# A change to a kernel

A Trainium2 kernel in raw Bass. Each change is traced through the code before it is run; then its result is given, and at the end why.

## The inputs

The reference program's inputs, by name, type and shape:

~~~text
x: float32 [3125, 32]
src: int32 [100000]
dst: int32 [100000]
edge_attr_2: float32 [100000, 2]
edge_attr_3: float32 [100000, 3]
edge_weight: float32 [100000]
node_vec1: float32 [3125, 1]
L0_gnn_w1: float32 [1, 64]
L0_gnn_b1: float32 [64]
L0_gnn_w2: float32 [64, 384]
L0_gnn_b2: float32 [384]
L1_gnn_stn1_w: float32 [125, 1, 64]
L1_gnn_stn1_b: float32 [64]
L1_gnn_stn2_w: float32 [125, 64, 64]
L1_gnn_stn2_b: float32 [64]
L1_gnn_stn3_w: float32 [64, 64]
L1_gnn_stn3_b: float32 [64]
L1_gnn_stn4_w: float32 [64, 3]
L1_gnn_stn4_b: float32 [3]
L1_gnn_conv_w: float32 [125, 32, 32]
L1_gnn_conv_b: float32 [32]
L2_gnn_weight: float32 [9, 32, 32]
L2_gnn_root_w: float32 [32, 32]
L2_gnn_root_b: float32 [32]
L3_gnn_W: float32 [32, 32]
L3_gnn_b: float32 [32]
~~~

## The kernel

This version passes the check below. Parts that the changes do not touch are left out, as marked.

~~~python
from contextlib import ExitStack
from math import pi, sqrt
import concourse.bass as bass
from concourse import mybir
F32 = mybir.dt.float32
BF16 = mybir.dt.bfloat16
FP16 = mybir.dt.float16
I32 = mybir.dt.int32
ALU = mybir.AluOpType
ACT = mybir.ActivationFunctionType
AX = mybir.AxisListType
P = 125
N = 3125
E = 100000
T = E // P
NT = N // P
C = 32
GMAX = 8
QW = 782
HW = QW // 2
NP4 = 4 * QW
KN = 125
KR = 100
LB = 100
# ... lines 25 to 35 left out
def build(nc, A, out):
    with ExitStack() as ctx:
        def sb(name, shape, dt=F32):
            return ctx.enter_context(nc.sbuf_tensor(name, shape, dt))
        def sem(name):
# ... lines 41 to 52 stand in the diff
        dstf = sb("dstf", [P, T])
        src_q, src_r = sb("src_q", [P, T]), sb("src_r", [P, T])
        dst_q, dst_r = sb("dst_q", [P, T]), sb("dst_r", [P, T])
        idx2 = sb("idx2", [P, T, 2], I32)
        idxk = sb("idxk", [P, T], I32)
        idx1s = sb("idx1s", [P, T], I32)
        idx1d = sb("idx1d", [P, T], I32)
        att3 = sb("att3", [P, T, 3])
        basis = sb("basis", [P, T * 9])
        unit = basis[:, 0:T * 5].rearrange("p (t k) -> p t k", k=5)
        basis8 = basis[:, 0:T * 8].rearrange("p (t k) -> p t k", k=8)
        basis9 = basis[:, :].rearrange("p (t k) -> p t k", k=9)
        ident = sb("ident", [128, 128])
        iota_h = sb("iota_h", [P, QW], FP16)
        quads = sb("quads", [P, GMAX, 4, C])
        zeros = sb("zeros", [P, 392], BF16)
        nodeT = sb("nodeT", [65, NP4])
# ... lines 70 to 75 stand in the diff
        work = sb("work", [128, WORK])
        ps = ctx.enter_context(nc.psum_tensor("ps", [128, 8, 512], F32))
        at = [0]
        def carve(parts, shape, dt=F32):
# ... lines 80 to 93 left out
        def bc(ap, shape):
            return ap.broadcast_to(shape)
        at[0] = 0
        stage_i = carve(LB, [2, NB, P], I32)
        iota_i = carve(P, [QW], I32)
# ... lines 99 to 106 stand in the diff
                    sp.dma_start(stage_i[:, k], A[a].rearrange("(b r p) -> r b p", r=LB, p=P)).then_inc(s["index"], 16)
                sp.dma_start(stage3, A["edge_attr_3"].rearrange("(b r p) c -> r b (p c)", r=LB, p=P)).then_inc(s["load"], 16)
                sp.dma_start(X[:, :, :], A["x"].rearrange("(j p) c -> p j c", p=P)).then_inc(s["load"], 16)
# ... lines 110 to 115 stand in the diff
                gp.iota(quads_i, [[1, 4], [0, C]], base=0, channel_multiplier=0).then_inc(s["const"], 1)
                gp.memset(ident[:, :], 0.0).then_inc(s["const"], 1)
                gp.wait_ge(s["const"], 3)
                gp.affine_select(out=ident[:, :], in_=ident[:, :], compare_op=ALU.not_equal, fill=1.0,
                                 base=0, pattern=[[-1, 128]], channel_multiplier=1).then_inc(s["const"], 1)
            @block.tensor
            def _(pe):
                pe.wait_ge(s["const"], 4)
                pe.wait_ge(s["float"], 1)
                for k in range(5):
                    if k == 2:
                        pe.wait_ge(s["load"], 80)
                    if k >= 4:
                        pe.wait_ge(s["copied"], k - 3)
                    for b in range(NB):
                        src = stage_f[:, k, b, :] if k < 2 else stage3[:, b, k - 2::3]
                        mm = pe.transpose(ps[0:P, 2 * (k % 4) + b // 4, (b % 4) * LB:(b % 4 + 1) * LB], src, ident[0:LB, 0:LB])
# ... lines 133 to 138 stand in the diff
                v.tensor_copy(iota_h[:, :], iota_i)
                v.tensor_copy(quads[:, :, :, :], bc(quads_i[:, None], [P, GMAX, 4, C]))
                v.memset(zeros[:, :], 0.0)
                for k in range(5):
                    v.wait_ge(s["turned"], k + 1)
                    src = ps[0:P, 2 * (k % 4):2 * (k % 4) + 2, 0:4 * LB]
                    to = (srcf[:, :], dstf[:, :], att3[:, :, 0], att3[:, :, 1], att3[:, :, 2])[k]
                    v.tensor_copy(to.rearrange("p (a b) -> p a b", a=2), src).then_inc(s["copied"], 1)
                v.wait_ge(s["copied"], 5)
                n = 0
                for f, q, r, i in ((srcf, src_q, src_r, idx1s), (dstf, dst_q, dst_r, idx1d)):
                    v.tensor_copy(i[:, :], f[:, :])
                    v.tensor_scalar(q[:, :], f[:, :], float(QW), None, ALU.is_ge).then_inc(s["quad"], 1)
                    for m in (2, 3):
                        n += 1
                        v.wait_ge(s["quad"], n)
                        v.scalar_tensor_tensor(q[:, :], f[:, :], float(m * QW), q[:, :], ALU.is_ge, ALU.add).then_inc(s["quad"], 1)
# ... lines 156 to 187 stand in the diff
                ins.then_inc(s, 1)
                cnt[0] += 1
                v.wait_ge(s, cnt[0])
            pos, i0, fr, b01, kn = spline_tmp
# ... lines 192 to 210 left out
        def two_step(eng, pairs, first, second, lead):
# ... lines 212 to 231 left out
        def zero_edge_sems(sp):
            for k in edge_sems.values():
                sp.sem_clear(k)
        def edge_phase(name, G, gathers, F, extra, quad, rest, more):
            at[0] = keep
            PAIRS = T // G // 2
# ... lines 238 to 256 left out
            with nc.Block() as block:
# ... lines 258 to 309 left out
                def _(a):
                    def round_parts(x, i):
                        a.wait_ge(s[f"message{x}"], i + 1)
                        a.activation(part[:, x, 0], msg[:, x], ACT.Copy).then_inc(s[f"high{x}"], 1)
                        a.wait_ge(s[f"residual{x}"], i + 1)
                        a.activation(part[:, x, 1], res, ACT.Copy).then_inc(s[f"middle{x}"], 1)
                    first = env.get("a_first")
                    two_step(a, PAIRS, first and (lambda x, i: first(a, x, i)), round_parts, 2)
                @block.tensor
                def _(pe):
# ... lines 320 to 332 left out
                    for b in range(2 * nacc):
                        mm = pe.matmul(ps[:, b, 0:HW], zeros[:, 0:128], zeros[:, 0:HW], start=True, stop=False, skip_group_check=True)
                        if b < 2:
                            mm.then_inc(s[f"scattered{b}"], 1)
                    first = env.get("pe_first")
# ... lines 338 to 342 left out
                    def _(sp):
                        env["sp"](sp)
        def unit_to_rows(eng, bank, dst, row):
            for q in range(4):
                for h in range(2):
                    c0 = q * QW + h * HW
                    o = eng(dst[row:row + 32, c0:c0 + HW], ps[32 * q:32 * q + 32, bank + h, 0:HW])
            return o
        def turn_to_nodes(pe, table, bank):
            for j in range(NT):
                mm = pe.transpose(ps[0:P, bank + j // 16, (j % 16) * 32:(j % 16) * 32 + 32], table[0:32, j * P:(j + 1) * P],
                                  ident[0:32, 0:32])
            return mm
        def nodes_of(bank):
            return ps[0:P, bank:bank + 2, :].rearrange("p b (j c) -> p (b j) c", c=32)[:, 0:NT, :]
        def turn_to_features(pe, nodes):
            for j in range(NT):
                mm = pe.transpose(ps[0:32, j // 4, (j % 4) * P:(j % 4 + 1) * P], nodes[:, j, :], ident[0:P, 0:P])
            return mm
        def copy_features(v, dst):
# ... lines 363 to 374 stand in the diff
            prods = carve(P, [2, G, 8, F])
            def message(v, env, x, i):
                g = 2 * i + x
                weights = basis8[:, bass.ds(g * G, G), :]
# ... lines 379 to 393 left out
        def elu(s, table, rows, bias):
            low = carve(rows, [NP4])
            def sca(a, start):
# ... lines 397 to 400 left out
            def vec(v, start):
                v.wait_ge(s, start + 1)
                v.tensor_scalar(low, table[0:rows, :], 0.0, None, ALU.min).then_inc(s, 1)
                v.wait_ge(s, start + 3)
                v.tensor_scalar(table[0:rows, :], table[0:rows, :], 0.0, None, ALU.max).then_inc(s, 1)
# ... lines 406 to 457 stand in the diff
                    sp.dma_start(wbig.rearrange("i (k o) -> i k o", k=KN), weight.rearrange("k i o -> i k o")).then_inc(s["weight"], 16)
                    with sp.Fori(0, NT) as j:
                        for h in range(2):
# ... lines 461 to 470 stand in the diff
                        pe.sem_inc(s[e], 3)
                    pe.wait_ge(s["weight"], 16)
                    with pe.Fori(0, NT) as j:
                        pe.wait_ge(s["tile"], j + 1)
                        for c, (k0, a, b) in enumerate(chunks):
                            pe.wait_ge(s[outs[(c - BANKS) % 2]], j * (per // 2) + ((c - BANKS) // 2 + 4))
                            pe.matmul(ps[0:P, c % BANKS, 0:(b - a) * F], hj, wbig[:, (25 * k0 + a) * F:(25 * k0 + b) * F],
                                      start=True, stop=True, skip_group_check=True).then_inc(s["product"], 1)
                def copy_out(eng, copy, e, j, first):
                    free = 0
# ... lines 481 to 495 stand in the diff
                    copy = lambda o, i: a.activation(o, i, ACT.Copy)
                    copy(hj, nodeT[0:F, 0:P]).then_inc(s["tile"], 1)
                    copy_out(a, copy, 0, 0, True)
                    with a.Fori(1, NT) as j:
                        a.wait_ge(s["product"], j * per)
                        copy(hj, nodeT[0:F, bass.ds(j * P, P)]).then_inc(s["tile"], 1)
                        copy_out(a, copy, 0, j, False)
                @block.vector
                def _(v):
                    if more_v:
                        more_v(v)
                    copy = lambda o, i: v.tensor_copy(o, i)
                    copy_out(v, copy, 1, 0, True)
# ... lines 509 to 521 stand in the diff
            elu3_a, elu3_v = elu(s["h3"], h3, 64, wbias[:, 2:3])
# ... lines 523 to 533 stand in the diff
                unit_to_rows(lambda o, i: a.activation(o, i, ACT.Copy), 0, nodeT, 0).then_inc(s["sum0"], 1)
                elu_a(a, 1)
                a.wait_ge(s["product"], 1)
                a.activation(h3[0:64, :].rearrange("p (b n) -> p b n", b=8), ps[0:64, :, 0:HW], ACT.Copy).then_inc(s["h3"], 1)
                elu3_a(a, 1)
            @block.tensor
            def _(pe):
                pe.wait_ge(s["load"], 48)
                pe.wait_ge(s["elu"], 6)
                for b in range(8):
                    mm = pe.matmul(ps[0:64, b, 0:HW], w3, nodeT[0:64, b * HW:(b + 1) * HW], start=True, stop=True)
# ... lines 545 to 547 left out
                for j in range(NT):
                    mm = pe.matmul(ps[0:P, 0, 3 * j:3 * j + 3], h3[:, j * P:(j + 1) * P], w4, start=True, stop=True)
                mm.then_inc(s["t"], 1)
            @block.vector
            def _(v):
                v.memset(h3[64:65, :], 1.0).then_inc(s["ones"], 1)
                unit_to_rows(lambda o, i: v.tensor_copy(o, i), 2, nodeT, 32).then_inc(s["sum1"], 1)
                v.wait_ge(s["sum0"], 1)
                v.wait_ge(s["sum1"], 1)
                v.tensor_tensor(nodeT[0:64, :], nodeT[0:64, :], rdegT[:, :], ALU.mult).then_inc(s["elu"], 1)
# ... lines 558 to 564 stand in the diff
        G0 = 4
        hid = carve(65, [2, G0 * P])
        wrow = carve(64, [2, G0 * P])
        keep = at[0]
# ... lines 569 to 575 stand in the diff
                sp.dma_start(w2all[0:64, :], A["L0_gnn_w2"]).then_inc(s["weights"], 16)
# ... lines 577 to 585 stand in the diff
                a.wait_ge(s["unit"], 5)
                a.activation(square, norm2, ACT.Sqrt).then_inc(s["root"], 1)
# ... lines 588 to 595 stand in the diff
                for k in (1, 2):
                    n += 1
                    v.wait_ge(s["unit"], n)
                    v.tensor_tensor(square, att3[:, :, k], att3[:, :, k], ALU.mult).then_inc(s["unit"], 1)
                    n += 1
                    v.wait_ge(s["unit"], n)
                    v.tensor_tensor(norm2, norm2, square, ALU.add).then_inc(s["unit"], 1)
# ... lines 603 to 620 left out
        def layer0(env):
# ... lines 622 to 659 left out
            def message(v, env, x, i):
# ... lines 661 to 663 left out
                def done(ins):
                    ins.then_inc(s["products"], 1)
                    n[0] += 1
                    v.wait_ge(s["products"], g * per + n[0])
# ... lines 668 to 694 left out
                v.tensor_copy(hx[:, :, :, 0:3], hu)
                v.tensor_tensor(c3, bc(qu[:, :, :, None], [P, G, 8, 3]), bc(r[:, :, None, 0:3], [P, G, 8, 3]), ALU.mult)
                done(v.tensor_copy(hx[:, :, :, 3:5], hu[:, :, :, 0:2]))
                v.tensor_tensor(c1, bc(r[:, :, None, 1:4], [P, G, 8, 3]), hx[:, :, :, 2:5], ALU.mult)
# ... lines 699 to 720 stand in the diff
                zero_edge_sems(sp)
            @block.scalar
            def _(a):
                unit_to_rows(lambda o, i: a.activation(o, i, ACT.Copy), 0, nodeT, 0).then_inc(s["sum"], 1)
                sca_norm(a)
            @block.tensor
            def _(pe):
                pe.wait_ge(s["sum"], 1)
# ... lines 729 to 735 stand in the diff
                unit_to_rows(lambda o, i: v.tensor_copy(o, i), 2, degT, 0).then_inc(s["deg"], 1)
                v.wait_ge(s["turned"], 2)
                v.tensor_copy(deg_d[:, :], nodes_of(6)[:, :, 0])
                v.tensor_tensor(X[:, :, :], X[:, :, :], nodes_of(4), ALU.add).then_inc(s["turned"], 1)
                v.wait_ge(s["turned"], 3)
                vec_norm(v)
                v.tensor_scalar(att3[:, :, :], att3[:, :, :], 0.0, 1.0, ALU.max, ALU.min).then_inc(s["spline"], 1)
                v.wait_ge(s["spline"], 1)
# ... lines 744 to 750 stand in the diff
        cb = carve(P, [C])
        wl2 = carve(33, [320])
        zl = carve(P, [NT, 288])
        root = carve(P, [NT, C])
        stage2 = carve(LB, [NB, P * 2])
# ... lines 756 to 762 stand in the diff
            def _(sp):
                zero_edge_sems(sp)
                sp.dma_start(stage2, A["edge_attr_2"].rearrange("(b r p) c -> r b (p c)", r=LB, p=P)).then_inc(s["load"], 16)
# ... lines 766 to 774 left out
            def _(a):
                unit_to_rows(lambda o, i: a.activation(o, i, ACT.Copy), 0, nodeT, 0).then_inc(s["sum"], 1)
                sca_norm(a)
            @block.tensor
# ... lines 779 to 785 stand in the diff
                for j in range(NT):
                    if j >= 8:
                        pe.wait_ge(s["copied"], j - 7)
                    pe.matmul(ps[0:P, j % 8, 0:320], nodeT[0:33, j * P:(j + 1) * P], wl2, start=True, stop=True).then_inc(s["product"], 1)
                pe.wait_ge(s["copied"], NT)
                for k in range(2):
                    for b in range(NB):
                        mm = pe.transpose(ps[0:P, 2 * k + b // 4, (b % 4) * LB:(b % 4 + 1) * LB], stage2[:, b, k::2], ident[0:LB, 0:LB])
# ... lines 794 to 797 left out
                v.tensor_tensor(nodeT[0:32, :], nodeT[0:32, :], rdegT[0:32, :], ALU.mult).then_inc(s["mean"], 1)
                v.wait_ge(s["load"], 80)
                v.tensor_tensor(X[:, :, :], X[:, :, :], bc(cb[:, None, :], [P, NT, C]), ALU.add).then_inc(s["added"], 1)
                v.wait_ge(s["added"], 1)
                v.wait_ge(s["turned"], 1)
                v.tensor_tensor(X[:, :, :], X[:, :, :], nodes_of(4), ALU.add).then_inc(s["added"], 1)
# ... lines 804 to 812 left out
                    v.tensor_copy(zl[:, j, :], ps[0:P, j % 8, 0:288]).then_inc(s["copied"], 1)
# ... lines 814 to 832 left out
        def nine_kernels(env):
            msg, s, G, rows = env["msg"], env["s"], env["G"], env["rows"]["z"]
# ... lines 835 to 845 left out
        keep = 0
        edge_phase("e4", 8, (("z", zl2_tab, idx1s[:, :], 1, 288),), 32, None, dst_q, dst_r, nine_kernels)
        at[0] = 0
        mask = carve(P, [NT])
# ... lines 850 to 856 stand in the diff
                zero_edge_sems(sp)
                sp.dma_start(mask, A["node_vec1"]).then_inc(s["load"], 16)
                sp.wait_ge(s["table"], 1)
                sp.dma_start(y3_tab.rearrange("(j p) c -> p j c", p=P), y3).then_inc(s["stored"], 16)
                sp.wait_ge(s["stored"], 16)
            @block.scalar
            def _(a):
                unit_to_rows(lambda o, i: a.activation(o, i, ACT.Copy), 0, nodeT, 0).then_inc(s["sum"], 1)
                a.wait_ge(s["dis"], 1)
                a.activation(dis_m, dis, ACT.Sqrt).then_inc(s["root"], 1)
                sca_norm(a)
            @block.tensor
            def _(pe):
                pe.wait_ge(s["sum"], 1)
                turn_to_nodes(pe, nodeT, 4).then_inc(s["turned"], 1)
            @block.vector
            def _(v):
                v.tensor_scalar(dis, deg_s[:, :], 1.0, None, ALU.max).then_inc(s["dis"], 1)
                v.tensor_scalar(rd, deg_d[:, :], 1.0, None, ALU.max).then_inc(s["rd"], 1)
                v.tensor_tensor(X[:, :, :], X[:, :, :], H[:, :, :], ALU.add).then_inc(s["added"], 1)
# ... lines 877 to 886 left out
                v.wait_ge(s["turned"], 1)
                v.tensor_tensor(H[:, :, :], nodes_of(4), bc(rd[:, :, None], [P, NT, C]), ALU.mult).then_inc(s["added"], 1)
                v.wait_ge(s["added"], 2)
# ... lines 890 to 896 stand in the diff
                v.wait_ge(s["dis"], 4)
                v.tensor_copy(y3[:, :, 32], dis)
                v.tensor_copy(y3[:, :, 33], dis_m)
                v.tensor_tensor(y3[:, :, 0:32], H[:, :, :], bc(dis_m[:, :, None], [P, NT, C]), ALU.mult).then_inc(s["table"], 1)
        def plain(env):
            G = env["G"]
# ... lines 903 to 907 left out
        at[0] = 0
        dis2, dis_2, num, den, zero = (carve(P, [NT]) for _ in range(5))
# ... lines 910 to 915 left out
            def _(sp):
                sp.dma_start(wl3, A["L3_gnn_W"]).then_inc(s["load"], 16)
                sp.dma_start(b3, A["L3_gnn_b"].rearrange("(a n) -> a n", a=1).broadcast_to([P, C])).then_inc(s["load"], 16)
                sp.wait_ge(s["out"], 3)
                sp.dma_start(out.rearrange("(j p) c -> p j c", p=P), X[:, :, :]).then_inc(s["stored"], 16)
                sp.wait_ge(s["stored"], 16)
            @block.scalar
            def _(a):
                unit_to_rows(lambda o, i: a.activation(o, i, ACT.Copy), 0, nodeT, 0).then_inc(s["sum"], 1)
                a.wait_ge(s["step"], 1)
                a.activation(dis_2, dis2, ACT.Sqrt).then_inc(s["root"], 1)
# ... lines 927 to 943 left out
                def done(ins):
                    ins.then_inc(s["step"], 1)
                    n[0] += 1
                    v.wait_ge(s["step"], n[0])
# ... lines 948 to 997 left out
~~~

## The check

Each version is built for the chip and then run in the instruction-level simulator with its race detector on. The run must end, and the outputs must be finite and agree with the reference within bounds. A version can fail by a data race, a semaphore race, a deadlock, NaN or inf, wrong values, a read of memory that it has not written, or a refusal by the build. The simulator fills memory that was never written with NaN and refuses most reads of bytes that still belong to an earlier tile. The race detector takes semaphore waits and drains, with what follows from them, as order. Queue order serves between TensorE's matmuls and transposes, except in the row-tile case below; on another engine it does not order a compute instruction's write after an earlier compute instruction's read, whatever the distance. It also counts as data races, when nothing orders them, two engines on one PSUM bank and 32-partition quadrant, reads included; two matmuls from different row tiles of one tiling mode into one bank and quadrant; and two Pool instructions in which different Q7 cores both read or both write the same 16 partitions, the cores being counted from each operand's start partition. A wait on an engine's compute instruction covers its earlier compute instructions. Most reads of SBUF or PSUM bytes last written under another tensor's name are refused, padding included.

## Change 1, to the kernel above

~~~diff
--- before.py
+++ after.py
@@ -41,12 +41,13 @@
             return ctx.enter_context(nc.semaphore(name))
         def dram(name, shape, dt=F32):
             return nc.dram_tensor(name, shape, dt, kind="Internal").ap()
-        h0_tab = dram("h0_tab", (N, C))
-        z2_tab = dram("z2_tab", (N * KR, 128))
+        h0_tab = dram("h0_tab", (N, C + 3))
+        z2_tab = dram("z2_tab", (N * KN, 64))
         z3_tab = dram("z3_tab", (N * KR, 64))
         t_tab = dram("t_tab", (N, 3))
         zl2_tab = dram("zl2_tab", (N, 288))
         y3_tab = dram("y3_tab", (N, 34))
+        s1_tab = [dram(f"s1_tab{k}", (N + P, 65)) for k in range(8)]
         X = sb("X", [P, NT, C])
         H = sb("H", [P, NT, C])
         srcf = sb("srcf", [P, T])
@@ -70,6 +71,7 @@
         rdegT = sb("rdegT", [64, NP4])
         deg_s = sb("deg_s", [P, NT])
         deg_d = sb("deg_d", [P, NT])
+        tn = sb("tn", [P, NT, 3])
         st1, st2, st3 = sb("st1", [P, NT]), sb("st2", [P, NT]), sb("st3", [P, NT])
         wbias = sb("wbias", [64, 4])
         WORK = 23600
@@ -99,8 +101,9 @@
         quads_i = carve(P, [4, C], I32)
         stage_f = carve(LB, [2, NB, P])
         stage3 = carve(LB, [NB, P * 3])
+        zero_rows = carve(P, [(N // P + 1) * 65])
         with nc.Block() as block:
-            s = {k: sem("set_" + k) for k in ("load", "index", "const", "float", "turned", "copied", "quad", "step", "unit")}
+            s = {k: sem("set_" + k) for k in ("load", "index", "const", "zero", "zeroed", "float", "turned", "copied", "quad", "step", "unit")}
             @block.sync
             def _(sp):
                 for k, a in enumerate(("src", "dst")):
@@ -110,6 +113,10 @@
                 for k, a in enumerate(("L1_gnn_stn1_b", "L1_gnn_stn2_b", "L1_gnn_stn3_b")):
                     sp.dma_start(wbias[:, k:k + 1], A[a].rearrange("(n a) -> n a", a=1)).then_inc(s["load"], 16)
                 sp.wait_ge(s["load"], 80)
+                sp.wait_ge(s["zero"], 1)
+                for t in s1_tab:
+                    sp.dma_start(t.rearrange("(p j) c -> p (j c)", p=P), zero_rows).then_inc(s["zeroed"], 16)
+                sp.wait_ge(s["zeroed"], 16 * len(s1_tab))
             @block.gpsimd
             def _(gp):
                 gp.iota(iota_i, [[1, QW]], base=0, channel_multiplier=0).then_inc(s["const"], 1)
@@ -133,6 +140,7 @@
                     mm.then_inc(s["turned"], 1)
             @block.vector
             def _(v):
+                v.memset(zero_rows, 0.0).then_inc(s["zero"], 1)
                 v.wait_ge(s["index"], 32)
                 v.tensor_copy(stage_f, stage_i).then_inc(s["float"], 1)
                 v.wait_ge(s["const"], 4)
@@ -156,32 +164,32 @@
                     n += 1
                     v.wait_ge(s["quad"], n)
                     v.scalar_tensor_tensor(r[:, :], q[:, :], -float(QW), f[:, :], ALU.mult, ALU.add)
-        def layer_norm(name):
-            s = sem(name + "_steps")
-            r = sem(name + "_root")
+        norm_steps, norm_root = sem("norm_steps"), sem("norm_root")
+        def layer_norm(layer):
+            s, r, n = norm_steps, norm_root, 9 * layer
             sq = carve(P, [NT, C])
             def vec(v):
                 v.tensor_reduce(st1[:, :], X[:, :, :], AX.X, ALU.add).then_inc(s, 1)
-                v.wait_ge(s, 1)
+                v.wait_ge(s, n + 1)
                 v.tensor_scalar(st2[:, :], st1[:, :], 1.0 / C, None, ALU.mult).then_inc(s, 1)
-                v.wait_ge(s, 2)
+                v.wait_ge(s, n + 2)
                 v.tensor_tensor(H[:, :, :], X[:, :, :], bc(st2[:, :, None], [P, NT, C]), ALU.subtract).then_inc(s, 1)
-                v.wait_ge(s, 3)
+                v.wait_ge(s, n + 3)
                 v.tensor_tensor(sq, H[:, :, :], H[:, :, :], ALU.mult).then_inc(s, 1)
-                v.wait_ge(s, 4)
+                v.wait_ge(s, n + 4)
                 v.tensor_reduce(st1[:, :], sq, AX.X, ALU.add).then_inc(s, 1)
-                v.wait_ge(s, 5)
+                v.wait_ge(s, n + 5)
                 v.tensor_scalar(st1[:, :], st1[:, :], 1.0 / C, 1e-5, ALU.mult, ALU.add).then_inc(s, 1)
-                v.wait_ge(r, 1)
+                v.wait_ge(r, layer + 1)
                 v.reciprocal(st3[:, :], st2[:, :]).then_inc(s, 1)
-                v.wait_ge(s, 7)
+                v.wait_ge(s, n + 7)
                 v.tensor_tensor(H[:, :, :], H[:, :, :], bc(st3[:, :, None], [P, NT, C]), ALU.mult).then_inc(s, 1)
-                v.wait_ge(s, 8)
+                v.wait_ge(s, n + 8)
                 v.tensor_scalar(H[:, :, :], H[:, :, :], 0.0, None, ALU.max).then_inc(s, 1)
             def sca(a):
-                a.wait_ge(s, 6)
+                a.wait_ge(s, n + 6)
                 a.activation(st2[:, :], st1[:, :], ACT.Sqrt).then_inc(r, 1)
-            return s, vec, sca
+            return vec, sca
         def spline_weights(v, s, base, pseudo, with_node, spline_tmp):
             cnt = [base]
             def done(ins):
@@ -363,12 +371,174 @@
             v.tensor_copy(dst[0:32, 0:24 * P].rearrange("p (b n) -> p b n", b=6), ps[0:32, 0:6, 0:4 * P])
             return v.tensor_copy(dst[0:32, 24 * P:N], ps[0:32, 6, 0:P])
         at[0] = 0
-        spline_tmp = (carve(P, [T, 3]), carve(P, [T, 3]), carve(P, [T, 3, 2]), carve(P, [T, 2, 2]), carve(P, [T]))
+        corner = carve(P, [T, 3])
+        frac = carve(P, [T, 3, 2])
+        hats = carve(P, [T, 3, 5])
+        after_hats = at[0]
+        dup_consts = carve(P, [P + 2])
+        dup_ints = carve(P, [P + 2], I32)
+        home = carve(P, [T])
+        hat_tmp = carve(P, [T, 3])
+        at[0] = T * 9
+        spline_tmp = (carve(P, [T, 3]), corner, frac, carve(P, [T, 2, 2]), carve(P, [T]))
         with nc.Block() as block:
             weights_done = sem("spline1")
+            consts_done = sem("spline1_consts")
+            @block.gpsimd
+            def _(gp):
+                gp.iota(dup_ints[:, 0:P], [[-1, P]], base=P, channel_multiplier=0).then_inc(consts_done, 1)
+                gp.iota(dup_ints[:, P:P + 1], [[0, 1]], base=P, channel_multiplier=-1).then_inc(consts_done, 1)
+                gp.iota(dup_ints[:, P + 1:P + 2], [[0, 1]], base=N, channel_multiplier=1).then_inc(consts_done, 1)
             @block.vector
             def _(v):
-                spline_weights(v, weights_done, 0, att3[:, :, :], False, spline_tmp)
+                n = spline_weights(v, weights_done, 0, att3[:, :, :], False, spline_tmp)
+                def done(ins):
+                    nonlocal n
+                    ins.then_inc(weights_done, 1)
+                    n += 1
+                    v.wait_ge(weights_done, n)
+                v.memset(hats[:, :, :, 4], 0.0)
+                for k in range(4):
+                    o = v.scalar_tensor_tensor(hats[:, :, :, k], corner, float(k), frac[:, :, :, 0], ALU.is_equal, ALU.mult)
+                done(o)
+                for k in range(4):
+                    done(v.scalar_tensor_tensor(hat_tmp, corner, float(k), frac[:, :, :, 1], ALU.is_equal, ALU.mult))
+                    done(v.tensor_tensor(hats[:, :, :, k + 1], hats[:, :, :, k + 1], hat_tmp, ALU.add))
+                v.wait_ge(consts_done, 3)
+                done(v.tensor_copy(dup_consts, dup_ints))
+                v.tensor_scalar(home, srcf[:, :], dup_consts[:, P + 1:P + 2], None, ALU.subtract)
+        D1 = 8
+        row = 65
+        PAIRS1 = T // D1 // 2
+        at[0] = 0
+        src_row = carve(128, [2, D1 * P], I32)
+        eq = carve(P, [2, D1, P])
+        bask = carve(P, [2, D1, KN])
+        ranked = carve(P, [D1, P])
+        bask2 = carve(P, [D1, 25])
+        assert at[0] <= T * 9
+        at[0] = after_hats + P + 2 + T
+        turned = carve(P, [2, D1, P])
+        sums = carve(P, [2, D1, row])
+        win1 = carve(P, [2, D1], I32)
+        first_rank = carve(P, [2, D1])
+        w1 = carve(KN, [64])
+        one = carve(P, [1])
+        with nc.Block() as block:
+            s = {f"{k}{x}": sem(f"c1_{k}{x}") for k in ("src_row", "ready", "step", "turned", "copied", "summed", "rows", "index") for x in range(2)}
+            s["weight"], s["one"], s["window"] = sem("c1_weight"), sem("c1_one"), sem("c1_window")
+            added = [sem(f"c1_added{k}") for k in range(D1)]
+            srcs = A["src"].rearrange("(a n) -> a n", a=1)
+            @block.sync
+            def _(sp):
+                sp.dma_start(w1, A["L1_gnn_stn1_w"].rearrange("k a o -> k (a o)")).then_inc(s["weight"], 16)
+                for x in range(2):
+                    sp.dma_start(src_row[:, x, :], srcs[:, x * D1 * P:(x + 1) * D1 * P].broadcast_to([128, D1 * P])).then_inc(s[f"src_row{x}"], 16)
+                with sp.Fori(1, PAIRS1) as i:
+                    for x in range(2):
+                        sp.wait_ge(s[f"ready{x}"], i)
+                        sp.nop(nofuse=True)
+                        sp.dma_start(src_row[:, x, :], srcs[:, bass.ds((2 * i + x) * (D1 * P), D1 * P)].broadcast_to([128, D1 * P])
+                                     ).then_inc(s[f"src_row{x}"], 16)
+            @block.vector
+            def _(v):
+                def group(x, i, first=False):
+                    g = 2 * i + x
+                    here = bass.ds(g * D1, D1)
+                    v.wait_ge(s[f"src_row{x}"], 16 * i + 16)
+                    if not first:
+                        v.wait_ge(s[f"summed{x}"], i)
+                    v.tensor_tensor(bask2.rearrange("p g (a b) -> p g a b", b=5), bc(hats[:, here, 0, :, None], [P, D1, 5, 5]),
+                                    bc(hats[:, here, 1, None, :], [P, D1, 5, 5]), ALU.mult).then_inc(s[f"step{x}"], 1)
+                    v.tensor_tensor(eq[:, x], src_row[0:P, x, :].rearrange("p (g e) -> p g e", g=D1),
+                                    bc(srcf[:, here][:, :, None], [P, D1, P]), ALU.is_equal).then_inc(s[f"step{x}"], 1)
+                    v.wait_ge(s[f"step{x}"], 4 * i + 1)
+                    v.tensor_tensor(bask[:, x].rearrange("p g (a b) -> p g a b", b=5), bc(bask2[:, :, :, None], [P, D1, 25, 5]),
+                                    bc(hats[:, here, 2, None, :], [P, D1, 25, 5]), ALU.mult).then_inc(s[f"ready{x}"], 1)
+                    v.wait_ge(s[f"step{x}"], 4 * i + 2)
+                    v.tensor_tensor(ranked, eq[:, x], bc(dup_consts[:, None, 0:P], [P, D1, P]), ALU.mult).then_inc(s[f"step{x}"], 1)
+                    v.wait_ge(s[f"step{x}"], 4 * i + 3)
+                    v.tensor_reduce(first_rank[:, x], ranked, AX.X, ALU.max).then_inc(s[f"step{x}"], 1)
+                    v.wait_ge(s[f"step{x}"], 4 * i + 4)
+                    v.scalar_tensor_tensor(first_rank[:, x], first_rank[:, x], dup_consts[:, P:P + 1], home[:, here],
+                                           ALU.is_equal, ALU.mult).then_inc(s["one"], 1)
+                    v.wait_ge(s["one"], g + 2)
+                    v.tensor_scalar(idxk[:, here], first_rank[:, x], dup_consts[:, P + 1:P + 2], None, ALU.add).then_inc(s[f"index{x}"], 1)
+                v.memset(one, 1.0).then_inc(s["one"], 1)
+                for x in range(2):
+                    group(x, 0, True)
+                with v.Fori(1, PAIRS1) as i:
+                    for x in range(2):
+                        group(x, i)
+            @block.tensor
+            def _(pe):
+                def turn(x, i):
+                    pe.wait_ge(s[f"ready{x}"], i + 1)
+                    for k in range(D1):
+                        mm = pe.matmul(ps[0:KN, 2 * x + k // 4, (k % 4) * P:(k % 4 + 1) * P], bask[:, x, k, :], eq[:, x, k, :],
+                                       start=True, stop=True, skip_group_check=True)
+                    mm.then_inc(s[f"turned{x}"], 1)
+                def multiply(x, i):
+                    pe.wait_ge(s[f"copied{x}"], i + 1)
+                    pe.wait_ge(s[f"rows{x}"], i + 1)
+                    for k in range(D1):
+                        pe.matmul(ps[0:P, 4 + x, 64 * k:64 * k + 64], turned[:, x, k, :], w1, start=True, stop=True, skip_group_check=True)
+                        mm = pe.matmul(ps[0:P, 6 + x, k:k + 1], eq[:, x, k, :], one, start=True, stop=True, skip_group_check=True)
+                    mm.then_inc(s[f"summed{x}"], 1)
+                pe.wait_ge(s["weight"], 16)
+                pe.wait_ge(s["one"], 1)
+                for x in range(2):
+                    pe.sem_inc(s[f"rows{x}"], 1)
+                two_step(pe, PAIRS1, turn, multiply, 1)
+            @block.scalar
+            def _(a):
+                def copy_turned(x, i):
+                    a.wait_ge(s[f"turned{x}"], i + 1)
+                    for h in range(2):
+                        o = a.activation(turned[:, x, 4 * h:4 * h + 4, :], ps[0:KN, 2 * x + h, 0:4 * P].rearrange("p (g e) -> p g e", g=4), ACT.Copy)
+                    o.then_inc(s[f"copied{x}"], 1)
+                def rows(x, i, first=False):
+                    a.wait_ge(s[f"summed{x}"], i + 1)
+                    if not first:
+                        for k in range(D1):
+                            a.wait_ge(added[k], 32 * i + (16 * x - 16))
+                    a.activation(sums[:, x, :, 64], ps[0:P, 6 + x, 0:D1], ACT.Copy)
+                    a.activation(sums[:, x, :, 0:64], ps[0:P, 4 + x, :].rearrange("p (g f) -> p g f", g=D1), ACT.Copy).then_inc(s[f"rows{x}"], 1)
+                copy_turned(0, 0)
+                copy_turned(1, 0)
+                rows(0, 0, True)
+                copy_turned(0, 1)
+                rows(1, 0, True)
+                with a.Fori(1, PAIRS1 - 1) as i:
+                    copy_turned(1, i)
+                    rows(0, i)
+                    copy_turned(0, i + 1)
+                    rows(1, i)
+                copy_turned(1, PAIRS1 - 1)
+                rows(0, PAIRS1 - 1)
+                rows(1, PAIRS1 - 1)
+            @block.gpsimd
+            def _(gp):
+                def add(x, i, first=False):
+                    g = 2 * i + x
+                    gp.wait_ge(s[f"index{x}"], i + 1)
+                    gp.tensor_copy(win1[:, x, :], idxk[:, bass.ds(g * D1, D1)]).then_inc(s["window"], 1)
+                    gp.wait_ge(s["window"], g + 1)
+                    gp.wait_ge(s[f"rows{x}"], i + 2)
+                    gp.nop(nofuse=True)
+                    for k in range(D1):
+                        if not first:
+                            gp.wait_ge(added[k], 32 * i + 16 * x)
+                            gp.nop(nofuse=True)
+                        gp.indirect_dma_start(s1_tab[k], bass.IndirectOffsetOnAxis(ap=win1[:, x, k:k + 1], axis=0), sums[:, x, k, :], None,
+                                              compute_op=ALU.add).then_inc(added[k], 16)
+                add(0, 0, True)
+                add(1, 0)
+                with gp.Fori(1, PAIRS1) as i:
+                    for x in range(2):
+                        add(x, i)
+                for k in range(D1):
+                    gp.wait_ge(added[k], 16 * (T // D1))
         def spline_conv(env):
             s, F, G, msg, rows = env["s"], env["F"], env["G"], env["msg"], env["rows"]["z"]
             runs = rows.shape[2] // G
@@ -406,52 +576,75 @@
                 v.wait_ge(s, start + 4)
                 v.scalar_tensor_tensor(table[0:rows, :], low, -1.0, table[0:rows, :], ALU.add, ALU.add).then_inc(s, 1)
             return sca, vec
-        keep = 0
-        edge_phase("e1", 4, (("z", A["L1_gnn_stn1_w"].rearrange("k a o -> k (a o)"), idx2[:, :, :].rearrange("p t k -> p (t k)"),
-                             2, 7 * 64),), 64, "ones", src_q, src_r, spline_conv)
+        at[0] = 0
+        parts = carve(P, [D1, NT, row])
+        mean = carve(P, [NT, 64])
+        rdeg = carve(P, [NT])
+        at_elu = at[0]
         at[0] = 0
         with nc.Block() as block:
-            s = {k: sem("n1_" + k) for k in ("sum0", "sum1", "turned", "elu")}
+            s = {k: sem("n1_" + k) for k in ("load", "sum", "mean", "turned", "copied", "elu")}
             elu_a, elu_v = elu(s["elu"], nodeT, 64, wbias[:, 0:1])
             @block.sync
             def _(sp):
-                zero_edge_sems(sp)
+                for k in range(D1):
+                    sp.dma_start(parts[:, k], s1_tab[k][0:N, :].rearrange("(j p) c -> p j c", p=P)).then_inc(s["load"], 16)
+                sp.wait_ge(s["load"], 16 * D1)
+            @block.vector
+            def _(v):
+                n = [0]
+                def done(ins):
+                    ins.then_inc(s["sum"], 1)
+                    n[0] += 1
+                    v.wait_ge(s["sum"], n[0])
+                v.wait_ge(s["load"], 16 * D1)
+                for step in (4, 2, 1):
+                    done(v.tensor_tensor(parts[:, 0:step], parts[:, 0:step], parts[:, step:2 * step], ALU.add))
+                total = parts[:, 0]
+                v.tensor_copy(deg_s[:, :], total[:, :, 64])
+                done(v.tensor_scalar(rdeg, total[:, :, 64], 1.0, None, ALU.max))
+                done(v.reciprocal(rdeg, rdeg))
+                v.tensor_tensor(mean, total[:, :, 0:64], bc(rdeg[:, :, None], [P, NT, 64]), ALU.mult).then_inc(s["mean"], 1)
+                v.wait_ge(s["turned"], 1)
+                v.tensor_copy(nodeT[0:64, 0:24 * P].rearrange("p (b n) -> p b n", b=6), ps[0:64, 0:6, 0:4 * P])
+                v.tensor_copy(nodeT[0:64, 24 * P:N], ps[0:64, 6, 0:P])
+                v.memset(nodeT[0:64, N:NP4], 0.0).then_inc(s["copied"], 1)
+                v.tensor_scalar(mean, bc(rdeg[:, :, None], [P, NT, 64]), 1.0, None, ALU.mult).then_inc(s["mean"], 1)
+                v.wait_ge(s["turned"], 2)
+                v.tensor_copy(rdegT[0:64, 0:24 * P].rearrange("p (b n) -> p b n", b=6), ps[0:64, 0:6, 0:4 * P])
+                v.tensor_copy(rdegT[0:64, 24 * P:N], ps[0:64, 6, 0:P])
+                v.memset(rdegT[0:64, N:NP4], 1.0).then_inc(s["copied"], 1)
+                v.wait_ge(s["copied"], 2)
+                v.sem_inc(s["elu"], 1)
+                elu_v(v, 1)
+            @block.tensor
+            def _(pe):
+                for k in range(2):
+                    pe.wait_ge(s["mean"], k + 1)
+                    if k:
+                        pe.wait_ge(s["copied"], 1)
+                    for j in range(NT):
+                        mm = pe.transpose(ps[0:64, j // 4, (j % 4) * P:(j % 4 + 1) * P], mean[:, j, :], ident[0:P, 0:P])
+                    mm.then_inc(s["turned"], 1)
             @block.scalar
             def _(a):
-                unit_to_rows(lambda o, i: a.activation(o, i, ACT.Copy), 0, nodeT, 0)
-                unit_to_rows(lambda o, i: a.activation(o, i, ACT.Copy), 4, rdegT, 0).then_inc(s["sum0"], 1)
                 elu_a(a, 1)
-            @block.tensor
-            def _(pe):
-                pe.wait_ge(s["sum0"], 1)
-                turn_to_nodes(pe, rdegT, 6).then_inc(s["turned"], 1)
-            @block.vector
-            def _(v):
-                unit_to_rows(lambda o, i: v.tensor_copy(o, i), 2, nodeT, 32)
-                v.wait_ge(s["sum0"], 1)
-                v.tensor_copy(rdegT[32:64, :], rdegT[0:32, :]).then_inc(s["sum1"], 1)
-                v.wait_ge(s["turned"], 1)
-                v.wait_ge(s["sum1"], 1)
-                v.tensor_copy(deg_s[:, :], nodes_of(6)[:, :, 0])
-                v.tensor_scalar(rdegT[:, :], rdegT[:, :], 1.0, None, ALU.max).then_inc(s["sum1"], 1)
-                v.wait_ge(s["sum1"], 2)
-                v.reciprocal(rdegT[:, :], rdegT[:, :]).then_inc(s["sum1"], 1)
-                v.wait_ge(s["sum1"], 3)
-                v.tensor_tensor(nodeT[0:64, :], nodeT[0:64, :], rdegT[:, :], ALU.mult).then_inc(s["elu"], 1)
-                elu_v(v, 1)
-        def table_block(name, F, weight, z_tab, more_v=None):
+        table_sems = {k: sem("table_" + k) for k in ("tile", "product", "out_a", "out_v")}
+        def table_block(name, F, weight, z_tab, paired, more_v=None):
             cuts = [0, 7, 13, 19, 25] if F == 64 else [0, 13, 25]
             chunks = [(k0, a, b) for k0 in range(5) for a, b in zip(cuts, cuts[1:])]
             per = len(chunks)
             half = [3 * (len(cuts) - 1), per]
+            KH = 50 if paired else 75
+            W = 2 * F if paired else F
             BANKS = 5
             at[0] = 0
             wbig = carve(F, [KN * F])
-            zst = carve(P, [4, 25, 2, F])
+            zst = carve(P, [100 if paired else KN, W])
             hj = carve(F, [P])
-            z = z_tab.rearrange("(n k) o -> n (k o)", k=KR)
+            z = z_tab.rearrange("(n k) o -> n k o", n=N)
             with nc.Block() as block:
-                s = {k: sem(name + "_" + k) for k in ("weight", "tile", "product", "out_a", "out_v", "stored0", "stored1")}
+                s = dict(table_sems, **{k: sem(name + "_" + k) for k in ("weight", "stored0", "stored1")})
                 outs = ("out_a", "out_v")
                 @block.sync
                 def _(sp):
@@ -461,10 +654,12 @@
                             for e in range(2):
                                 sp.wait_ge(s[outs[e]], j * (per // 2) + (3 + (half[h] + 1 - e) // 2))
                             sp.nop(nofuse=True)
-                            sp.dma_start(z[bass.ds(j * P, P), h * 100 * F:(h + 1) * 100 * F],
-                                         zst[:, 2 * h:2 * h + 2].rearrange("p a b c f -> p (a b c f)")).then_inc(s[f"stored{h}"], 16)
+                            rows = slice(0, KH) if h == 0 else slice(KH, zst.shape[1])
+                            for first, many in ((0, 112), (112, P - 112)):
+                                sp.dma_start(z[bass.ds(j * P + first, many), rows, :], zst[first:first + many, rows, :]
+                                             ).then_inc(s[f"stored{h}"], 16)
                     for h in range(2):
-                        sp.wait_ge(s[f"stored{h}"], 16 * NT)
+                        sp.wait_ge(s[f"stored{h}"], 32 * NT)
                 @block.tensor
                 def _(pe):
                     for e in outs:
@@ -481,15 +676,15 @@
                     for c, (k0, a, b) in enumerate(chunks):
                         if c % 2 != e:
                             continue
-                        while not first and free < 2 and k0 >= (0, 2)[free]:
-                            eng.wait_ge(s[f"stored{free}"], 16 * j)
+                        while not first and free < 2 and k0 >= (0, 2 if paired else 3)[free]:
+                            eng.wait_ge(s[f"stored{free}"], 32 * j)
                             free += 1
                         eng.wait_ge(s["product"], j * per + (c + 1))
                         src = ps[0:P, c % BANKS, 0:(b - a) * F].rearrange("p (k f) -> p k f", f=F)
-                        if k0 > 0:
-                            o = copy(zst[:, k0 - 1, a:b, 1, :], src)
-                        if k0 < 4:
-                            o = copy(zst[:, k0, a:b, 0, :], src)
+                        if paired and k0 > 0:
+                            o = copy(zst[:, 25 * (k0 - 1) + a:25 * (k0 - 1) + b, F:2 * F], src)
+                        if not paired or k0 < 4:
+                            o = copy(zst[:, 25 * k0 + a:25 * k0 + b, 0:F], src)
                         o.then_inc(s[outs[e]], 1)
                 @block.scalar
                 def _(a):
@@ -509,13 +704,13 @@
                     with v.Fori(1, NT) as j:
                         copy_out(v, copy, 1, j, False)
         def add_node(v):
-            v.scalar_tensor_tensor(idxk[:, :], dstf[:, :], float(KR), idx2[:, :, 0], ALU.mult, ALU.add)
-        table_block("z2", 64, A["L1_gnn_stn2_w"], z2_tab, add_node)
+            for k in range(2):
+                v.scalar_tensor_tensor(idx2[:, :, k], dstf[:, :], float(KN), idx2[:, :, k], ALU.mult, ALU.add)
+        table_block("z2", 64, A["L1_gnn_stn2_w"], z2_tab, False, add_node)
         keep = 0
-        edge_phase("e2", 4, (("z", z2_tab, idxk[:, :], 1, 7 * 128),), 64, None, src_q, src_r, spline_conv)
+        edge_phase("e2", 4, (("z", z2_tab, idx2[:, :, :].rearrange("p t k -> p (t k)"), 2, 7 * 64),), 64, None, src_q, src_r, spline_conv)
         at[0] = 0
         w3, w4, h3 = carve(64, [64]), carve(65, [3]), carve(65, [NP4])
-        tn = carve(P, [NT, 3])
         with nc.Block() as block:
             s = {k: sem("n2_" + k) for k in ("load", "sum0", "sum1", "elu", "h3", "product", "ones", "t", "tn", "stored")}
             elu_a, elu_v = elu(s["elu"], nodeT, 64, wbias[:, 1:2])
@@ -523,11 +718,13 @@
             @block.sync
             def _(sp):
                 zero_edge_sems(sp)
+                for k in table_sems.values():
+                    sp.sem_clear(k)
                 sp.dma_start(w3, A["L1_gnn_stn3_w"]).then_inc(s["load"], 16)
                 sp.dma_start(w4[0:64, :], A["L1_gnn_stn4_w"]).then_inc(s["load"], 16)
                 sp.dma_start(w4[64:65, :], A["L1_gnn_stn4_b"].rearrange("(a n) -> a n", a=1)).then_inc(s["load"], 16)
                 sp.wait_ge(s["tn"], 1)
-                sp.dma_start(t_tab.rearrange("(j p) c -> p j c", p=P), tn).then_inc(s["stored"], 16)
+                sp.dma_start(t_tab.rearrange("(j p) c -> p j c", p=P), tn[:, :, :]).then_inc(s["stored"], 16)
                 sp.wait_ge(s["stored"], 16)
             @block.scalar
             def _(a):
@@ -558,7 +755,7 @@
                 elu_v(v, 1)
                 elu3_v(v, 1)
                 v.wait_ge(s["t"], 1)
-                v.tensor_copy(tn, ps[0:P, 0, 0:3 * NT].rearrange("p (j c) -> p j c", c=3)).then_inc(s["tn"], 1)
+                v.tensor_copy(tn[:, :, :], ps[0:P, 0, 0:3 * NT].rearrange("p (j c) -> p j c", c=3)).then_inc(s["tn"], 1)
         at[0] = 0
         w2mix = carve(65, [384])
         w1c = carve(64, [2])
@@ -569,7 +766,7 @@
         w2all = carve(65, [384])
         norm2, square = carve(P, [T]), carve(P, [T])
         with nc.Block() as block:
-            ns, vec_norm, sca_norm = layer_norm("norm0")
+            vec_norm, sca_norm = layer_norm(0)
             s = {k: sem("l0_" + k) for k in ("weights", "unit", "root", "store", "mix")}
             @block.sync
             def _(sp):
@@ -577,9 +774,10 @@
                 sp.dma_start(w2all[64:65, :], A["L0_gnn_b2"].rearrange("(a n) -> a n", a=1)).then_inc(s["weights"], 16)
                 sp.dma_start(w1c[:, 0:1], A["L0_gnn_w1"].rearrange("a n -> n a")).then_inc(s["weights"], 16)
                 sp.dma_start(w1c[:, 1:2], A["L0_gnn_b1"].rearrange("(n a) -> n a", a=1)).then_inc(s["weights"], 16)
-                sp.wait_ge(ns, 9)
-                sp.dma_start(h0_tab.rearrange("(j p) c -> p j c", p=P), H[:, :, :]).then_inc(s["store"], 16)
-                sp.wait_ge(s["store"], 16)
+                sp.wait_ge(norm_steps, 9)
+                sp.dma_start(h0_tab[:, 0:C].rearrange("(j p) c -> p j c", p=P), H[:, :, :]).then_inc(s["store"], 16)
+                sp.dma_start(h0_tab[:, C:C + 3].rearrange("(j p) c -> p j c", p=P), tn[:, :, :]).then_inc(s["store"], 16)
+                sp.wait_ge(s["store"], 32)
             @block.scalar
             def _(a):
                 sca_norm(a)
@@ -588,8 +786,6 @@
             @block.vector
             def _(v):
                 vec_norm(v)
-                v.tensor_copy(idx2[:, :, 0], dstf[:, :])
-                v.tensor_copy(idx2[:, :, 1], srcf[:, :])
                 v.memset(hid[64:65, :, :], 1.0)
                 n = 0
                 v.tensor_tensor(norm2, att3[:, :, 0], att3[:, :, 0], ALU.mult).then_inc(s["unit"], 1)
@@ -699,22 +895,21 @@
                 done(v.tensor_tensor(c2, bc(r[:, :, None, 2:5], [P, G, 8, 3]), hx[:, :, :, 1:4], ALU.mult))
                 v.tensor_tensor(c3, c3, gu, ALU.add)
                 done(v.tensor_tensor(c1, c1, c2, ALU.subtract))
-                ts = env["rows"]["t"][:, x].rearrange("p (g k) c -> p g k c", k=2)
                 a3 = att3[:, bass.ds(g * G, G), :]
-                v.wait_ge(s[f"t{x}"], 32 * G * i + 32 * G)
-                done(v.tensor_tensor(a3, a3, ts[:, :, 0], ALU.add))
-                v.tensor_tensor(a3, a3, ts[:, :, 1], ALU.subtract)
+                v.wait_ge(s[f"t{x}"], 16 * G * i + 16 * G)
+                done(v.tensor_tensor(a3, a3, env["rows"]["t"][:, x], ALU.add))
+                v.tensor_tensor(a3, a3, rows[:, :, 32:35], ALU.subtract)
                 v.tensor_tensor(env["msg"][:, x, :, 8:32].rearrange("p g (u o) -> p g u o", o=3), c1, c3, ALU.add
                                 ).then_inc(s[f"message{x}"], 1)
                 assert n[0] == per
             env.update(sp=sp_prog, a_first=hidden, v_begin=v_begin, pe_first=radial, message=message)
-        edge_phase("e0", G0, (("h", h0_tab, idx1s[:, :], 1, C), ("t", t_tab, idx2[:, :, :].rearrange("p t k -> p (t k)"), 2, 3)),
+        edge_phase("e0", G0, (("h", h0_tab, idx1s[:, :], 1, C + 3), ("t", t_tab, idx1d[:, :], 1, 3)),
                    32, "ones", dst_q, dst_r, layer0)
         at[0] = 0
         spline_tmp = (carve(P, [T, 3]), carve(P, [T, 3]), carve(P, [T, 3, 2]), carve(P, [T, 2, 2]), carve(P, [T]))
         degT = carve(32, [NP4])
         with nc.Block() as block:
-            ns, vec_norm, sca_norm = layer_norm("norm1")
+            vec_norm, sca_norm = layer_norm(1)
             s = {k: sem("n0_" + k) for k in ("sum", "deg", "turned", "features", "spline")}
             @block.sync
             def _(sp):
@@ -729,7 +924,7 @@
                 turn_to_nodes(pe, nodeT, 4).then_inc(s["turned"], 1)
                 pe.wait_ge(s["deg"], 1)
                 turn_to_nodes(pe, degT, 6).then_inc(s["turned"], 1)
-                pe.wait_ge(ns, 9)
+                pe.wait_ge(norm_steps, 18)
                 turn_to_features(pe, H).then_inc(s["features"], 1)
             @block.vector
             def _(v):
@@ -744,7 +939,7 @@
                 spline_weights(v, s["spline"], 1, att3[:, :, :], True, spline_tmp)
                 v.wait_ge(s["features"], 1)
                 copy_features(v, nodeT)
-        table_block("z3", 32, A["L1_gnn_conv_w"], z3_tab)
+        table_block("z3", 32, A["L1_gnn_conv_w"], z3_tab, True)
         keep = 0
         edge_phase("e3", 8, (("z", z3_tab, idxk[:, :], 1, 7 * 64),), 32, None, src_q, src_r, spline_conv)
         at[0] = 0
@@ -756,7 +951,7 @@
         att2 = carve(P, [T, 2])
         hats = carve(P, [T, 2, 3])
         with nc.Block() as block:
-            ns, vec_norm, sca_norm = layer_norm("norm2")
+            vec_norm, sca_norm = layer_norm(2)
             s = {k: sem("n4_" + k) for k in ("load", "sum", "mean", "turned", "added", "features", "product", "copied",
                                               "stored", "att", "att_in", "hat")}
             @block.sync
@@ -779,7 +974,7 @@
             def _(pe):
                 pe.wait_ge(s["mean"], 1)
                 turn_to_nodes(pe, nodeT, 4).then_inc(s["turned"], 1)
-                pe.wait_ge(ns, 9)
+                pe.wait_ge(norm_steps, 27)
                 turn_to_features(pe, H).then_inc(s["turned"], 1)
                 pe.wait_ge(s["features"], 1)
                 pe.wait_ge(s["load"], 80)
@@ -850,7 +1045,7 @@
         dis, dis_m, rd = carve(P, [NT]), carve(P, [NT]), carve(P, [NT])
         y3 = carve(P, [NT, 34])
         with nc.Block() as block:
-            ns, vec_norm, sca_norm = layer_norm("norm3")
+            vec_norm, sca_norm = layer_norm(3)
             s = {k: sem("n5_" + k) for k in ("load", "sum", "turned", "rd", "root", "dis", "added", "guard", "table", "stored")}
             @block.sync
             def _(sp):
@@ -890,7 +1085,7 @@
                 v.tensor_tensor(X[:, :, :], X[:, :, :], H[:, :, :], ALU.add).then_inc(s["added"], 1)
                 v.wait_ge(s["added"], 3)
                 vec_norm(v)
-                v.wait_ge(ns, 9)
+                v.wait_ge(norm_steps, 36)
                 big = 3.4028234663852886e38
                 v.tensor_scalar(H[:, :, :], H[:, :, :], -big, big, ALU.max, ALU.min).then_inc(s["guard"], 1)
                 v.wait_ge(s["guard"], 1)
~~~

### Trace

1. The hunks, in order.
- Tables: `h0_tab` is 35 wide, `z2_tab` is (N*125, 64), and eight `s1_tab` of (3250, 65) are new.
- `tn` becomes an SBUF tensor.
- Setup: `zero_rows`, semaphores `zero` and `zeroed`, eight zeroing DMAs.
- `layer_norm`: shared semaphores with base `9 * layer`.
- New hat block: `corner`, `frac`, `hats`, `dup_consts`, `dup_ints`, `home`, `hat_tmp`.
- New scatter block: `src_row`, `eq`, `bask`, `ranked`, `bask2`, `turned`, `sums`, `win1`, PSUM banks 0 to 7, accumulating DMAs.
- n1 block: sums the eight tables, makes `nodeT`, `rdegT`, `deg_s`.
- `table_block`: a paired flag, split stores, shared semaphores.
- e2 takes `idx2` with two rows per edge; e0 takes `idx1d` and a 35-wide h row.
- Later norms wait on 9, 18, 27 and 36.

2. SBUF total in bytes, with T=800 and NT=25. X and H take 6400, srcf and dstf 6400, the q and r tensors 12800, idx2 6400, idxk/idx1s/idx1d 9600, att3 9600, basis 28800, ident 512, iota_h 1564, quads 4096, zeros 784, nodeT and rdegT 25024, deg 200, st 300, wbias 16, work 94400. The sum is 206896, and `tn` adds 300, giving 207196. gives way to: The Trainium skill's SBUF page gives about 208 KiB usable. It fits by about 5,500.

3. Setup. `zero_rows` is 26*65 = 1690 words, and 3250 = 125*26 matches `"(p j) c -> p (j c)"`. The memset increments `zero`, SP waits for 1, and the end wait is 16*8 = 128 after eight DMAs. Closed.

4. Norms. There are nine increments of `s` per layer: eight named before the final max, the max being the ninth (n+1 to n+9). The root wait is `layer + 1`. The external waits 9, 18, 27, 36 match. Layers are in separate blocks.

5. Hat block layout, in words of `work`. `corner` 0..2400, `frac` 2400..7200, `hats` 7200..19200, so `after_hats` = 19200. Then `dup_consts` is 127 words, 19200..19327. `dup_ints` is 19327..19454. `home` is 19454..20254. `hat_tmp` is 20254..22654. The other spline temporaries start at 7200 and lie under `hats`. Whether `spline_weights` ends with a wait and returns its count stands in left-out lines, so no claim is made there.

6. Scatter block layout. `src_row` 2000, `eq` 2000, `bask` 2000, `ranked` 1000, `bask2` 200 make 7200, and the assert against T*9 = 7200 holds. Next comes `at[0] = after_hats + P + 2 + T` = 19200 + 127 + 800 = 20127. `turned` takes 2000 words from there, `sums` 1040, `win1` 16, `first_rank` 16, `w1` 64, `one` 1: end 23264, under 23600.

7. Question: does 20127 clear everything still live? `dup_consts` ends at 19327, so it does. `home` ends at 20254, because `dup_ints` lies in front of it. The restart counts `dup_consts` and `home` but not the 127 words of `dup_ints`. So `turned[:, 0, 0, :]` (20127..20252) and two words of `turned[:, 0, 1, :]` lie over `home` columns 673..799. `carve` itself is left out, but sequential word allocation is what the assert and the offsets use; padding between carves would only move `home` further up.

8. Is `home` read that late? `group` has `home[:, here]` with `here = bass.ds(g * D1, D1)`. For g=0 the columns are 0..7, words 19454..19461, safe. For g=83 they are 664..671, words 20118..20125, safe. For g=84 (x=0, i=42) they are 672..679, words 20126..20133, inside `turned[:, 0, 0]`. For g=99 they are 792..799, words 20246..20253. So sixteen groups read overlapped bytes.

9. Is the ACT write ordered with that DVE read? In group(0, 42) VectorE does the `bask` multiply with `.then_inc(s["ready0"], 1)`, reaching 43, and only then ranked, the reduce and the `scalar_tensor_tensor` that reads `home`. PE `turn(0, 42)` waits ready0 ≥ 43 and increments turned0 to 43. ACT `copy_turned(0, 42)` waits turned0 ≥ 43 and writes `turned[:, 0, 0:4]`. Its wait is met by an instruction in front of the `home` read. VectorE's waits on `step0` and `one` concern itself. Nothing orders write and read, so the pair is a race. The earlier write, `copy_turned(0, 41)`, is ordered before the read through summed0 ≥ 42, so the value read is already a basis product rather than src − N − p.

10. Consequence in value. Where the edge is first of its node, the index becomes N + p + a basis value in place of src, and those edges are lost. With p=124 a value above a half might even reach 3250, past the last row. This comes only from trip 42 on, alongside the race.

11. Other orders in this block. SP reloads `src_row` after ready{x} ≥ i, and the `bask` op follows the `eq` op on VectorE, so the wait covers it. `eq` is rewritten after summed{x} ≥ i. `bask2` and `ranked` are shared by both x, but group(1, i) starts after waits on step0 = 4i+4 and on `one`. `one` is 1 after the memset, and group g waits g+2. All close.

12. ACT rewrites `sums[:, x]` after `added[k]` ≥ 32i + 16x − 16: for x=0, i=1 that is 16, DMA (0,0); for x=1, i=49 it is 1568, DMA 98, which is (1,48). GpSimd waits 32i + 16x before each accumulate on one table, so one is in flight, as the DMA page demands for accumulates to one destination. The last wait 16*100 = 1600 fits. Within one DMA, first edges carry distinct src and the rest distinct N+p.

13. PSUM. `turn` uses banks 0,1 or 2,3, `multiply` banks 4+x and 6+x. ACT reads them only after `turned` or `summed`, and PE rewrites 4+x after rows{x} ≥ i+1, with PE's own 1 as start. VectorE does not touch PSUM here. Row widths 4*125 = 500 and 8*64 = 512 fit a bank.

14. n1: parts 8*25*65 = 13000 words, mean 1600; the tree adds 4, 2, 1 with waits. Transposes for the second turn wait `copied` ≥ 1, whose memset follows the two PSUM copies on VectorE. `table_block` stores: two DMAs per half and 32 per trip match `32 * j`. Unpaired, half 0 is rows 0..74, k0 0..2, and the free waits at k0 0 and 3 agree.

15. Ranking. The overlap of `turned` with `home` is reached on every schedule from group 84. It gives an unordered ACT write and DVE read of the same SBUF words, and wrong indices follow from it. The race detector is expected to report first; wrong values or an out-of-range row would be the later effects. The forecast is a data race.

Verdict before the run: it fails with a data race (chance of passing: 4 in 100).

### Result

The version failed with a data race.

~~~text
RaceCondition: Single-core race (core 0)
WRITE(work) without proper synchronization with prior op READ(work) which is DVE instruction #645, but this WRITE is only synchronized with DVE instructions through #642.
Prior Instruction I-371 : DVE TensorScalarPtr out=[dt.float32@work_set+23183:[[23600, 125], [1, 8]]] in=[dt.float32@work_set+23183:[[23600, 125], [1, 8]], dt.float32@work_set+19325:[[23600, 125], [1, 1]], dt.float32@work_set:R[DVE_tmp_376][[23600, 125], [1, 8]]] op0=AluOpType.is_equal reverse0=False op1=AluOpType.mult reverse1=False apply_transpose=False is_tensor_scalar_addr=False is_scalar_tensor_tensor=True is_tensor_tensor_scan=False negate_second_output=False  update:S[c1_one]++1
Current Instruction I-608 : ACT Activation wait:S[c1_turned0]>=R[Activation_tmp_605] out=[dt.float32@work_set+20127:[[23600, 125], [1, 500]]] in=[dt.float32@ps_set:[[4096, 125], [1, 500]], 0, 1, 0] func=ActivationFunctionType.Copy 
~~~

## Trying a fix

Steps 7 to 9 found this fault. The ACT write at 20127 is `turned[:, 0, 0:4]`; its `c1_turned0` wait reaches VectorE only through #642. The operand at R[DVE_tmp_376] is `home`, read by #645. A repair must put all of `home` below 20127; `dup_ints`, dead after its block, may lie above.

~~~diff
--- before.py
+++ after.py
@@ -377,6 +377,6 @@
         after_hats = at[0]
         dup_consts = carve(P, [P + 2])
+        home = carve(P, [T])
         dup_ints = carve(P, [P + 2], I32)
-        home = carve(P, [T])
         hat_tmp = carve(P, [T, 3])
         at[0] = T * 9
~~~

`home` now takes words 19327 to 20127, exactly what `after_hats + P + 2 + T` reserves. `dup_ints` takes 20127 to 20254, and its last read is in the preceding block. `hat_tmp` keeps its place, and the scatter block still ends at 23264 of 23600, so no space is added. The remaining risk is a later fault hidden by this one, in the n1 sum, the z2 rows or the wider h rows of e0, where some lines are left out. Chance of passing: 80 in 100.

The patched version passed the check.

The run confirms that carving `home` before `dup_ints` cures the fault; the patched version was not run on a chip. The n1 sum, the z2 rows and the wider h rows passed along with it, though no run tested them alone. The patch gives up no overlap and no part of the change. The cause's "must put all of `home` below 20127" is too strong: restarting at 20254 would also clear it, ending at 23391 of 23600.

## Why change 1 failed

A buffer that a later block still reads must not share bytes with anything that block writes before the last read. Here `home` therefore has to end at or below the second restart, where `turned` begins. The hand-written `after_hats + P + 2 + T` counts only `dup_consts` and `home`; the change wrote that offset but carved `dup_ints` between them. Before the change, neither of the buffers `home` and `turned` existed.

A chip would be harmed too (not run): from `copy_turned(0, 0)` on, ScalarE has destroyed the tail of `home`, which later groups turn into scatter indices, whatever the timing.

The trace in hindsight. The forecast was right, and steps 7 to 9 decided it.

Step 8, "words 20126..20133, inside `turned[:, 0, 0]`": word 20126 lies one before `turned`. Its "792..799, words 20246..20253" is right.

Step 9, "the value read is already a basis product": `turned` holds sums of basis values over the edges of a tile with equal source. Step 10 builds on this; such a sum can exceed one, so p=124 is not the only partition from which 3250 might be reached.

Step 5 left the end of `spline_weights` open, and step 7 rested on the unseen `carve`. The first result confirms the sequential layout, and the patched version passed with the left-out lines as they are. The wrong indices were never observed: the failing run stopped at the race.

To carry over. When a later block restarts a scratch allocator at a hand-written offset to keep earlier buffers alive, add up every buffer carved in front of the last live one, dead ones included, and compare its end with the restart.
